# A change to a kernel

A Trainium2 kernel in raw Bass. Each change is traced through the code before it is run; then its result is given, and at the end why.

## The inputs

From the reference program:

~~~python
kernel_name = 'mk_adj_resnorm_d2_adj_r2_a21315'
_drawn_inputs = setup_inputs
def setup_inputs(seed: int=0):
    np.random.seed(seed)
    _w = jnp.asarray
    def _rec_inputs():
        import jax
        import jax.numpy as jnp
        _gk = jax.random.key(seed)
        x = -0.000929 + 1 * jax.random.normal(jax.random.fold_in(_gk, 1), (4096, 128), jnp.float32)
        _a = jax.random.bernoulli(jax.random.fold_in(_gk, 2), 0.000976562, (4096, 4096))
        _af = _a.astype(jnp.float32)
        adj = _af
        return (x, adj)
    x, adj = _rec_inputs()
    def _L0_gnn_setup():
        import jax, jax.numpy as jnp
        import numpy as np
        N, D = (4096, 128)
        EDGE_PROB = 0.005
        COS_EPS = 1e-08
        key = jax.random.key(seed)
        kx, ka = jax.random.split(key)
        x = jax.random.normal(kx, (N, D), dtype=jnp.float32)
        adj = (jax.random.uniform(ka, (N, N)) < EDGE_PROB).astype(jnp.float32)
        return {'t': jnp.float32(0.0), 'x': x, 'adj': adj, 'alpha': jnp.float32(0.5), 'beta': jnp.float32(1.0)}
    _L0_gnn_all = _L0_gnn_setup()
    _L0_gnn_in = {k: v for k, v in _L0_gnn_all.items() if k in ('t', 'alpha', 'beta')}
    del _L0_gnn_all
    def _L1_gnn_setup():
        import jax, jax.numpy as jnp
        import numpy as np
        N = 8192
        IN_DIM = 128
        OUT_DIM = 128
        key = jax.random.key(seed)
        k1, k2, k3 = jax.random.split(key, 3)
        X = jax.random.normal(k1, (N, IN_DIM), dtype=jnp.float32)
        adjm = jax.random.uniform(k2, (N, N), dtype=jnp.float32)
        stdv = float(np.sqrt(2.0 / (IN_DIM + OUT_DIM)))
        weights = jax.random.uniform(k3, (IN_DIM, OUT_DIM), dtype=jnp.float32, minval=-stdv, maxval=stdv)
        return {'X': X, 'adjm': adjm, 'weights': weights}
    _L1_gnn_all = _L1_gnn_setup()
    _L1_gnn_in = {k: v for k, v in _L1_gnn_all.items() if k in ('weights',)}
    del _L1_gnn_all
    return {'x': x, 'adj': adj, 'L0_gnn_t': _L0_gnn_in['t'], 'L0_gnn_alpha': _L0_gnn_in['alpha'], 'L0_gnn_beta': _L0_gnn_in['beta'], 'L1_gnn_weights': _L1_gnn_in['weights']}
def setup_inputs(seed=0):
    import zlib
    import numpy as np
    out = dict(_drawn_inputs(seed))
    spreads = {}
    factors = {}
    for name, (base, spread) in spreads.items():
        noise = np.random.default_rng([zlib.crc32(name.encode()), seed]).standard_normal(out[name].shape)
        drawn = base * np.exp(spread * noise) if base else spread * noise
        out[name] = jnp.asarray(drawn.astype(out[name].dtype))
    for name, factor in factors.items():
        out[name] = (out[name] * factor).astype(out[name].dtype)
    return out
~~~

## The kernel

This version passes the check below. Parts that the changes do not touch are left out, as marked.

~~~python
from contextlib import ExitStack
import concourse.bass as bass
from concourse import mybir
ALU = mybir.AluOpType
ACT = mybir.ActivationFunctionType
AX = mybir.AxisListType
F32 = mybir.dt.float32
F16 = mybir.dt.float16
F8 = mybir.dt.float8e4
U8 = mybir.dt.uint8
U32 = mybir.dt.uint32
I32 = mybir.dt.int32
P = 128
K = 4
BANK = 512
BYTE_ONE = 64
BYTE_F8 = 2.0
XN_SCALE = 64.0
E_SCALE = 4096.0
X_SCALE = 4096.0
W_SCALE = 128.0
LN_EPS = 1e-5
MIN_NORM = 1e-8
LOWEST = -3.0e38
def two_layer_gnn(nc, x, adj, alpha, beta, weights, out):
    N, D = x.shape
    R = N // P
    B = R // K
    CH = 1024
    C = N // CH
    TC = CH // P
    H = N // BANK
    TH = BANK // P
    LAG = 3
    TB = 4
    EXP_ORDER = (2, 3, 0, 1)
    ATTEND_ORDER = (0, 4, 1, 5, 2, 6, 3, 7)
    X_ORDER = (0, 2, 1, 3)
    G = 4
    assert D == P and C == 4 and H == 8 and R == 32 and B == 8
    with ExitStack() as ctx:
        def sb(name, shape, dt):
            return ctx.enter_context(nc.sbuf_tensor(name, shape, dt))
        def psum(name, shape, dt):
            return ctx.enter_context(nc.psum_tensor(name, shape, dt))
        def sem(name):
            return ctx.enter_context(nc.semaphore(name))
        packT = sb("packT", [P, R, CH // K], U32)
        stage = sb("stage", [P, G, N // K], U32)
# ... lines 50 to 52 left out
        x_parts = sb("x_parts", [P, R, 2 * D], F16)
# ... lines 54 to 56 left out
        scores = sb("scores", [P, 2, N], F32)
        u = sb("u", [P, R, D], F32)
        eT_parts = sb("eT_parts", [P, TB, 2, BANK], F16)
        e_parts = sb("e_parts", [P, 2, 2, CH], F16)
        eTx = sb("eTx", [P, 2, 2, 2 * TC, P], F16)
        ident = sb("ident", [P, P], F32)
        col = sb("col", [P, 30], F32)
        packed = sb("packed", [P, 2, CH // K], U32)
        norm = sb("norm", [P, R], F32)
# ... lines 66 to 73 left out
        def c(n):
            return col[:, n:n + 1]
        alpha_c, beta_c, e_alpha, sigma, u_scale, abs_beta = (c(n) for n in range(6))
        neg_max = [c(6), c(29)]
        total, r_total, gain = (c(n) for n in range(7, 10))
# ... lines 79 to 87 left out
        ps_e = psum("ps_e", [P, 4, BANK], F32)
        ps_acc = psum("ps_acc", [P, BANK], F32)
        ps_at = psum("ps_at", [P, BANK], F32)
        x_loaded = [sem(f"x_loaded{q}") for q in range(C)]
# ... lines 92 to 107 left out
        sign_done = sem("sign_done")
# ... lines 109 to 120 left out
        u_init = sem("u_init")
        cast_done = sem("cast_done")
        pack_step = sem("pack_step")
        packed_done = sem("packed_done")
        adj_turned = sem("adj_turned")
# ... lines 126 to 130 left out
        e_turned = sem("e_turned")
        e_hi = sem("e_hi")
        e_lo = sem("e_lo")
        ex_hi = sem("ex_hi")
        ex_lo = sem("ex_lo")
        ex_turned = [sem(f"ex_turned{n}") for n in range(2)]
        attn_part = sem("attn_part")
        u_half = sem("u_half")
        attn_read = sem("attn_read")
        total_done = sem("total_done")
        deg_done = sem("deg_done")
        deg_root = sem("deg_root")
        dis_done = sem("dis_done")
# ... lines 144 to 176 left out
        attn_ps = [ps_acc[:, :], ps_e[:, 3, :]]
# ... lines 178 to 182 left out
        words = [adj_bytes[:, q, :].bitcast(U32).rearrange("p (i w) -> p i w", i=C) for q in range(2)]
        packed_f = [packed[:, q, :].bitcast(F32) for q in range(2)]
        stage8 = [stage[:, n, :].bitcast(F8).rearrange("p (b i k) -> p b i k", b=B, k=K) for n in range(G)]
        def score_bank(h, start):
            return ps_e[:, h - 2 if h < 4 else h - 4, :] if start and h % 4 >= 2 else ps_s[:, h % 2, :]
        block = ctx.enter_context(nc.Block())
        @block.sync
        def _(sp):
            sp.dma_start(x_b[:, 0:2, :], x_v[:, 0:2, :]).then_inc(x_loaded[0], 16)
            sp.dma_start(alpha_c, alpha.rearrange("(a o) -> a o", o=1).to_broadcast([P, 1])).then_inc(small_loaded, 16)
            sp.dma_start(beta_c, beta.rearrange("(a o) -> a o", o=1).to_broadcast([P, 1])).then_inc(small_loaded, 16)
            for q in range(1, C):
                sp.dma_start(x_b[:, 2 * q:2 * q + 2, :], x_v[:, 2 * q:2 * q + 2, :]).then_inc(x_loaded[q], 16)
            sp.dma_start(wts_early, weights).then_inc(w_loaded, 16)
            def land_piece(b, k, i):
                sp.dma_start(land[:, i, :], adj_v[b, k, :, i * CH:(i + 1) * CH]).then_inc(land_full[i], 16)
            def turn_ex(r, q, n):
                sp.wait_ge(ex_lo, 2 * r + (n + 1))
                sp.dma_start_transpose(eTx[:, q, n, :, :],
                                       e_parts[:, n, :, :].rearrange("p a j -> p (a j)")).wait_op(
                                           x_loaded[0], 16, "sem-ge").then_inc(ex_turned[n], 16)
            for i in range(C):
                land_piece(0, 0, i)
            for k in range(1, K):
                for i in range(C):
                    sp.wait_ge(cast_done, (k - 1) * C + i + 1)
                    land_piece(0, k, i)
                    if k == K - 1 and i == 1:
                        turn_ex(0, 0, 1)
                if k == K - 2:
                    turn_ex(0, 0, 0)
                if k == K - 1:
                    turn_ex(1, 1, 0)
            with sp.Fori(1, B) as b:
                for k in range(K):
                    r, q = b * K + (k - 3), (k + 1) % 2
                    for i in range(C):
                        sp.wait_ge(cast_done, b * (K * C) + ((k - 1) * C + i + 1))
                        land_piece(b, k, i)
                        if i == 1:
                            turn_ex(r, q, 1)
                    turn_ex(r + 1, 1 - q, 0)
            for r in (R - 3, R - 2, R - 1):
                turn_ex(r, r % 2, 1)
                if r < R - 1:
                    turn_ex(r + 1, (r + 1) % 2, 0)
            sp.wait_ge(e_turned, R * TB)
            sp.wait_ge(ex_lo, 2 * R)
            sp.dma_start(wts, weights).then_inc(w_loaded, 16)
            with sp.Fori(0, B - 1) as b:
                sp.wait_ge(out_done, b * K + K)
                sp.dma_start(out_v[b], u_b[:, b, :]).then_inc(out_stored, 16)
            for part, r in ((slice(0, 3 * D), R - 1), (slice(3 * D, 4 * D), R)):
                sp.wait_ge(out_done, r)
                sp.dma_start(out_v[B - 1, :, part], u_b[:, B - 1, part]).then_inc(out_stored, 16)
            sp.wait_ge(out_stored, 16 * (B + 1))
        @block.gpsimd
        def _(pool):
# ... lines 241 to 245 left out
            def unit_rows(q):
                pool.wait_ge(rnorm_done, q + 1)
                nc.gpsimd.tensor_tensor(
                    early[:, q * CH:(q + 1) * CH].rearrange("p (r d) -> p r d", d=D), x_keep[:, q * TC:(q + 1) * TC, :],
                    norm_r[:, q * TC:(q + 1) * TC].unsqueeze(2).to_broadcast([P, TC, D]),
                    ALU.mult).then_inc(xn_done[q], 1)
            def sign_block(r, q, first=False):
                if not first:
                    pool.wait_ge(s_done, r * H - H)
                nc.gpsimd.tensor_tensor(xn_signed[:, q, :, :], xn_parts[:, :, bass.ds(r * P, P)],
                                        sign_beta.unsqueeze(2).to_broadcast([P, 2, P]), ALU.mult).then_inc(signed, 1)
            def pack(r, q, first=False):
                pool.wait_ge(cast_done, r * C + C)
                if not first:
                    pool.wait_ge(adj_turned, r - 1)
                nc.gpsimd.tensor_tensor(packed[:, q, :], words[q][:, 0, :], words[q][:, 1, :],
                                        ALU.add).then_inc(pack_step, 1)
                pool.wait_ge(pack_step, 2 * r + 1)
                nc.gpsimd.tensor_tensor(packed[:, q, :], packed[:, q, :], words[q][:, 2, :],
                                        ALU.add).then_inc(pack_step, 1)
                pool.wait_ge(pack_step, 2 * r + 2)
                nc.gpsimd.tensor_tensor(packed[:, q, :], packed[:, q, :], words[q][:, 3, :],
                                        ALU.add).then_inc(packed_done, 1)
            def ex_high(r, q, n, first=False):
                pool.wait_ge(exp_done, r * C + (n + 1))
                if not first:
                    pool.wait_ge(ex_turned[n], r * 16)
                nc.gpsimd.tensor_scalar(e_parts[:, n, 0, :], scores[:, q, (n + 2) * CH:(n + 3) * CH], E_SCALE, 1.0,
                                        ALU.mult, ALU.mult).wait_op(sign_done, 1, "sem-ge").then_inc(ex_hi, 1)
            unit_rows(1)
            unit_rows(3)
            pool.wait_ge(sign_done, 1)
            pool.wait_ge(xnt_lo, 1)
            sign_block(0, 0, first=True)
            sign_block(1, 1, first=True)
            pool.wait_ge(scales_done, 1)
            for n, q in enumerate(X_ORDER):
                x_q, u_q = x_keep[:, q * TC:(q + 1) * TC, :], u[:, q * TC:(q + 1) * TC, :]
                x_both = x_parts[:, q * TC:(q + 1) * TC, :]
                nc.gpsimd.tensor_scalar(u_q, x_q, x_up, 1.0, ALU.mult, ALU.mult).then_inc(x_scaled, 1)
                nc.gpsimd.tensor_scalar(x_both[:, :, 0:D], x_q, x_up, 1.0, ALU.mult, ALU.mult).then_inc(x_hi, 1)
                pool.wait_ge(x_scaled, n + 1)
                pool.wait_ge(x_hi, n + 1)
                nc.gpsimd.tensor_tensor(x_both[:, :, D:2 * D], u_q, x_both[:, :, 0:D], ALU.subtract).then_inc(x_lo, 1)
                if n == 0:
                    pack(0, 0, first=True)
                    ex_high(0, 0, 0, first=True)
                    ex_high(0, 0, 1, first=True)
                if n == 2:
                    sign_block(2, 0)
            pack(1, 1, first=True)
            ex_high(1, 1, 0)
            ex_high(1, 1, 1)
            pool.wait_ge(sigma_done, 1)
            for n, q in enumerate(X_ORDER):
                pool.wait_ge(x_lo, n + 1)
                v = u[:, q * TC:(q + 1) * TC, :].rearrange("p r d -> p (r d)")
                nc.gpsimd.tensor_scalar(v, v, u_scale, 1.0, ALU.mult, ALU.mult).then_inc(u_init, 1)
            sign_block(3, 1)
            pack(2, 0)
            ex_high(2, 0, 0)
            ex_high(2, 0, 1)
            with pool.Fori(2, R - 3, 2) as r:
                sign_block(r + 2, 0)
                pack(r + 1, 1)
                ex_high(r + 1, 1, 0)
                ex_high(r + 1, 1, 1)
                sign_block(r + 3, 1)
                pack(r + 2, 0)
                ex_high(r + 2, 0, 0)
                ex_high(r + 2, 0, 1)
            pack(R - 1, 1)
            pool.wait_ge(dis_done, 1)
            for q in range(C):
                y_q = x_keep[:, q * TC:(q + 1) * TC, :]
                nc.gpsimd.tensor_tensor(y_q, y_q, norm_r[:, q * TC:(q + 1) * TC].unsqueeze(2).to_broadcast([P, TC, D]),
                                        ALU.mult).then_inc(y_done, 1)
                pool.wait_ge(y_done, q + 1)
                nc.gpsimd.tensor_scalar(y_parts[:, q * TC:(q + 1) * TC, 0, :], y_q, 1.0, 1.0,
                                        ALU.mult, ALU.mult).then_inc(y_hi, 1)
                if q < 2:
                    ex_high(R - 1, 1, q)
        @block.scalar
        def _(act):
            def squares(q):
                act.wait_ge(x_loaded[q], 16)
                nc.scalar.activation(early[:, q * CH:(q + 1) * CH],
                                     x_keep[:, q * TC:(q + 1) * TC, :].rearrange("p r d -> p (r d)"),
                                     ACT.Square).then_inc(squares_done, 1)
            def block_squares(q):
                act.wait_ge(x_loaded[q], 16)
                for r in range(q * TC, (q + 1) * TC):
                    ins = nc.scalar.activation(early[:, r * P:(r + 1) * P], x_keep[:, r, :], ACT.Square,
# ... lines 339 to 344 left out
            def cast(r, q, i, first=False):
                if not first:
                    act.wait_ge(packed_done, r - 1)
                act.wait_ge(land_full[i], r * 16 + 16)
                nc.scalar.activation(adj_bytes[:, q, i * CH:(i + 1) * CH], land[:, i, :], ACT.Copy,
                                     scale=float(BYTE_ONE >> i), accum_out=deg[:, i, bass.ds(r, 1)]).then_inc(cast_done, 1)
# ... lines 351 to 367 left out
            act.wait_ge(small_loaded, 32)
            nc.scalar.activation(e_alpha, alpha_c, ACT.Exp, scale=-1.0).then_inc(alpha_exp, 1)
            act.wait_ge(scales_done, 1)
            cast(1, 1, 1, first=True)
            def exps(r, q, i):
                if i == EXP_ORDER[0]:
                    act.wait_ge(max_done, r + 1)
                piece = scores[:, q, i * CH:(i + 1) * CH]
                nc.scalar.activation(piece, piece, ACT.Exp, bias=neg_max[q], scale=abs_beta,
                                     accum_out=csum[:, q, i:i + 1]).then_inc(exp_done, 1)
            def e_high(r, b, start=False):
                act.wait_ge(e_turned, r * TB + (b + 1))
                if not start:
                    act.wait_ge(attn_part, r * H + (ATTEND_ORDER.index(b) + 1 - H))
                nc.scalar.activation(eT_parts[:, b, 0, :], ps_e[:, b % 2, :], ACT.Copy,
                                     scale=E_SCALE).then_inc(e_hi, 1)
            def row(r, q, start=False):
                for h in range(H):
                    if h % 2 == 0:
                        e_high(r, h // 2, start)
                    if h < C:
                        cast(r + 2, q, h)
                    else:
                        exps(r + 1, 1 - q, EXP_ORDER[h - C])
            exps(0, 0, 2)
            cast(1, 1, 2, first=True)
            exps(0, 0, 3)
            exps(0, 0, 0)
            cast(1, 1, 3, first=True)
            exps(0, 0, 1)
            row(0, 0, start=True)
            row(1, 1)
            with act.Fori(2, R - 3, 2) as r:
                row(r, 0)
                row(r + 1, 1)
            e_high(R - 2, 0)
            act.wait_ge(deg_done, 1)
            nc.scalar.activation(dis[:, :], dis[:, :], ACT.Sqrt).then_inc(deg_root, 1)
            e_high(R - 2, 1)
            nc.scalar.activation(table_loads[1], eps_c, ACT.Exp)
            for h in range(C, H):
                if h % 2 == 0:
                    e_high(R - 2, h // 2)
                exps(R - 1, 1, EXP_ORDER[h - C])
            for b in range(TB):
                e_high(R - 1, b)
                if b == 0:
                    nc.scalar.activation(table_loads[2], eps_c, ACT.Sqrt)
            def root(r, q, base):
                act.wait_ge(var_done, r + (base + 1))
                nc.scalar.activation(std[:, q:q + 1], var[q], ACT.Sqrt, bias=eps_c).then_inc(std_done, 1)
            def turned_out(r, n):
                act.wait_ge(x1_done, r + 1)
                nc.scalar.activation(u[:, r, :], x1_now[:, n, :], ACT.Copy).then_inc(x1_kept, 1)
                act.wait_ge(x1_turned, r + 1)
                nc.scalar.activation(x1t[:, n % 2, :], ps_s[:, n % 2, 0:P], ACT.Copy).then_inc(x1t_done, 1)
            def xw_high(r, n):
                act.wait_ge(xw_done, r + 1)
# ... lines 426 to 442 left out
            def sum_high(r, n):
                act.wait_ge(rows_done, r + (R + 1))
                nc.scalar.activation(summed[:, n % 2, :], ps_e[:, n, 0:D], ACT.Copy, scale=w_down).then_inc(hi_scaled, 1)
# ... lines 446 to 455 left out
        def _(dve):
# ... lines 457 to 478 left out
            def unit_rows(q):
                dve.wait_ge(rnorm_done, q + 1)
                nc.vector.tensor_tensor(
                    early[:, q * CH:(q + 1) * CH].rearrange("p (r d) -> p r d", d=D), x_keep[:, q * TC:(q + 1) * TC, :],
                    norm_r[:, q * TC:(q + 1) * TC].unsqueeze(2).to_broadcast([P, TC, D]),
                    ALU.mult).then_inc(xn_done[q], 1)
# ... lines 485 to 519 left out
            def store_adj(r):
                dve.wait_ge(adj_turned, r + 1)
                nc.vector.tensor_copy(packT[:, r, :], ps_at[:, 0:CH // K].bitcast(U32)).then_inc(adj_stored, 1)
            def mask(r, q, h, start=False):
                dve.wait_ge(s_done, r * H + (h + 1))
                if not start and h < TB:
                    dve.wait_ge(e_turned, r * TB + (h + 1 - 2 * TB))
                if not start and h >= TB:
                    dve.wait_ge(ex_lo, 2 * r + (h // 2 - 1 - 4))
                dve.wait_ge(cast_done, r * C + (h // 2 + 1))
                o = h * BANK
                nc.vector.tensor_tensor_reduce(
                    scores[:, q, o:o + BANK].rearrange("p (k q) -> p k q", k=K),
                    score_bank(h, r == 0 if start else False).rearrange("p (k q) -> p k q", k=K),
                    adj_bytes[:, q, o:o + BANK].rearrange("p (q k) -> p k q", k=K),
                    1.0 / (XN_SCALE * XN_SCALE * (BYTE_ONE >> (h // 2))), LOWEST, ALU.mult, ALU.max, cmax[:, q, h:h + 1]
                ).wait_op(sign_done, 1, "sem-ge").then_inc(scores_done, 1)
            def row_max(r, q):
                dve.wait_ge(scores_done, r * H + H)
                nc.vector.tensor_reduce(top, cmax[:, q, :], AX.X, ALU.max, negate=True).then_inc(top_done, 1)
                dve.wait_ge(top_done, r + 1)
                nc.vector.tensor_scalar(neg_max[q], top, abs_beta, None, ALU.mult).then_inc(max_done, 1)
            def e_low(r, b):
                dve.wait_ge(e_hi, r * TB + (b + 1))
                nc.vector.scalar_tensor_tensor(eT_parts[:, b, 1, :], ps_e[:, b % 2, :], E_SCALE,
                                               eT_parts[:, b, 0, :], ALU.mult, ALU.subtract).then_inc(e_lo, 1)
            def ex_low(r, q, n):
                dve.wait_ge(ex_hi, 2 * r + (n + 1))
                nc.vector.scalar_tensor_tensor(e_parts[:, n, 1, :], scores[:, q, (n + 2) * CH:(n + 3) * CH], E_SCALE,
                                               e_parts[:, n, 0, :], ALU.mult, ALU.subtract).then_inc(ex_lo, 1)
            def attn_add(r, q):
                dve.wait_ge(attn_part, r * H + H)
                dve.wait_ge(total_done, 3 * r + 3)
                nc.vector.scalar_tensor_tensor(u[:, r, :], attn_ps[q][:, 0:D], gain, u[:, r, :],
                                               ALU.mult, ALU.add).then_inc(u_half, 1)
                dve.wait_ge(u_half, r + 1)
                nc.vector.scalar_tensor_tensor(u[:, r, :], attn_ps[q][:, D:2 * D], gain, u[:, r, :],
                                               ALU.mult, ALU.add).then_inc(attn_read, 1)
            def total_step(r, q, n, start=False):
                if n == 0:
                    dve.wait_ge(exp_done, r * C + C)
                    ins = nc.vector.tensor_reduce(total, csum[:, q, :], AX.X, ALU.add)
                elif n == 1:
                    dve.wait_ge(total_done, 3 * r + 1)
                    ins = nc.vector.reciprocal(r_total, total)
                else:
                    dve.wait_ge(total_done, 3 * r + 2)
                    if not start:
                        dve.wait_ge(attn_read, r)
                    ins = nc.vector.tensor_scalar(gain, r_total, attn_scale, None, ALU.mult)
                ins.then_inc(total_done, 1)
# ... lines 571 to 586 left out
            def stage_block(r, n, pieces=range(C)):
                for i in pieces:
                    nc.vector.tensor_scalar(stage[:, n, i * CH // K:(i + 1) * CH // K], packT[:, r, :], i,
                                            BYTE_ONE * 0x01010101, ALU.logical_shift_left,
                                            ALU.bitwise_and).then_inc(staged, 1)
            def degrees(n):
                if n < C - 1:
                    link(nc.vector.scalar_tensor_tensor(dis[:, :], deg[:, n + 1, :], float(2 << n),
                                                        dis[:, :] if n else deg[:, 0, :], ALU.mult, ALU.add))
                if n == C - 2:
                    nc.vector.tensor_scalar(dis[:, :], dis[:, :], 1.0 / BYTE_ONE, 1.0,
                                            ALU.mult, ALU.max).then_inc(deg_done, 1)
                if n == C - 1:
                    dve.wait_ge(deg_root, 1)
                    link(nc.vector.reciprocal(dis[:, :], dis[:, :]))
                    nc.vector.tensor_scalar(norm_r[:, :], dis[:, :], x_up, None, ALU.mult).then_inc(dis_done, 1)
                    nc.vector.tensor_scalar(dis_out[:, :], dis[:, :], dif_scale, None, ALU.mult).then_inc(dis_done, 1)
            def y_low(q):
                dve.wait_ge(y_hi, q + 1)
                nc.vector.tensor_tensor(y_parts[:, q * TC:(q + 1) * TC, 1, :], x_keep[:, q * TC:(q + 1) * TC, :],
                                        y_parts[:, q * TC:(q + 1) * TC, 0, :], ALU.subtract).then_inc(y_lo, 1)
            def row(r, q, start=False, second=False, last_two=False):
                for h in range(H):
                    if last_two and h == 0:
                        degrees(0)
                        degrees(1)
                        degrees(2)
                    if last_two and h == 2:
                        degrees(3)
                    if h < C:
                        mask(r + 1, 1 - q, h + C, start)
                    elif not last_two:
                        mask(r + 2, q, h - C)
                    if last_two and h in (4, 5):
                        stage_block(0, 0, ((0, 1), (2, 3))[h % 2])
                    if h % 2 == 0:
                        e_low(r, h // 2)
                    if h == 1:
                        ex_low(r, q, 1)
                    if h == 3:
                        row_max(r + 1, 1 - q)
                    if h == 5 and not start:
                        if second:
                            dve.wait_ge(u_init, C)
                        attn_add(r - 1, 1 - q)
                    if h == 6:
                        store_adj(r)
                    if last_two and h == 6:
                        y_low(0)
                    if h == 7:
                        ex_low(r + 1, 1 - q, 0)
                    if last_two and h == 7:
                        stage_block(1, 1, (0, 1))
                    if h in (3, 4, 6):
                        total_step(r, q, (3, 4, 6).index(h), start)
            row(0, 0, start=True)
            row(1, 1, second=True)
            with dve.Fori(2, R - 3, 2) as r:
                row(r, 0)
                row(r + 1, 1)
            dve.wait_ge(cast_done, C * R)
            row(R - 2, 0, last_two=True)
            dve.wait_ge(adj_stored, R - 1)
            for h in range(H):
                if h % 2 == 0:
                    e_low(R - 1, h // 2)
                if h == 1:
                    ex_low(R - 1, 1, 1)
                if h in (0, 2, 4):
                    y_low(h // 2 + 1)
                if h == 0:
                    stage_block(1, 1, (2, 3))
                if h == 5:
                    attn_add(R - 2, 0)
                    store_adj(R - 1)
                    stage_block(2, 2)
                if h in (3, 4, 6):
                    total_step(R - 1, 1, (3, 4, 6).index(h))
            stage_block(3, 3)
            attn_add(R - 1, 1)
            dve.wait_ge(dis_done, 2)
            dve.wait_ge(adj_stored, R)
            def spread(r, q, base):
                dve.wait_ge(relu_done if base else sums_read, r + 1)
                nc.vector.bn_stats(stats[:, :], u[:, r, :]).wait_op(sign_done, 1, "sem-ge").then_inc(bn_done, 1)
                dve.wait_ge(bn_done, r + (base + 1))
                nc.vector.bn_aggr(mv[:, q, :], stats[:, :]).wait_op(sign_done, 1, "sem-ge").then_inc(var_done, 1)
            def head0(r, n, first=False):
                ps = sum_ps[n] if first else ps_e[:, n, :]
                nc.vector.scalar_tensor_tensor(u[:, r, :], ps[:, 0:D], dis_out[:, bass.ds(r, 1)], u[:, r, :],
# ... lines 677 to 739 left out
        def _(pe):
            pe.wait_ge(ident_done, 1)
            def keep_busy(n):
                for _ in range(n):
                    nc.tensor.matmul(ps_acc[:, 0:P], ident[:, :], ident[:, :], start=True, stop=True)
# ... lines 745 to 763 left out
            def turn_adj(r, q, first=False):
                if first:
                    pe.wait_ge(scales_done, 1)
                else:
                    pe.wait_ge(adj_stored, r)
                pe.wait_ge(packed_done, r + 1)
                for n in range(CH // K // P):
                    ins = nc.tensor.transpose(ps_at[:, n * P:(n + 1) * P], packed_f[q][:, n * P:(n + 1) * P],
                                              ident[:, :])
                ins.then_inc(adj_turned, 1)
            def cosines(r, q, h, start=False):
# ... lines 775 to 783 left out
                for part, other in ((0, 0), (0, 1), (1, 0)):
                    ins = nc.tensor.matmul(score_bank(h, start), xn_signed[:, q, part, :], xn_parts[:, other, o:o + BANK],
                                           start=(part == 0 and other == 0), stop=(part == 1))
                ins.then_inc(s_done, 1)
            def turn_e(r, q, b, start=False):
                if b % 2 == 0:
                    pe.wait_ge(exp_done, r * C + (EXP_ORDER.index(b // 2) + 1))
                if not (start and b < 2):
                    pe.wait_ge(e_lo, r * TB + (b - 1))
                for n in range(TH):
                    t = TH * b + n
                    ins = nc.tensor.transpose(ps_e[:, b % 2, n * P:(n + 1) * P], scores[:, q, t * P:(t + 1) * P],
                                              ident[:, :])
                ins.then_inc(e_turned, 1)
            def attend(r, q, k, start=False, early=False):
                b = ATTEND_ORDER[k]
                if b < TB:
                    pe.wait_ge(e_lo, r * TB + (b + 1))
                else:
                    pe.wait_ge(ex_turned[b // 2 - 2], r * 16 + 16)
                if k == 0 and not early:
                    pe.wait_ge(attn_read, r - 1)
                if start:
                    pe.wait_ge(x_lo, X_ORDER.index(b // 2) + 1)
                for n in range(TH):
                    t = TH * b + n
                    if b < TB:
                        hi, lo = (eT_parts[:, b, a, n * P:(n + 1) * P] for a in range(2))
                    else:
                        hi, lo = (eTx[:, q, b // 2 - 2, a * TC + t % TC, :] for a in range(2))
                    nc.tensor.matmul(attn_ps[q][:, 0:2 * D], hi, x_parts[:, t, :],
                                     start=(k == 0 and n == 0), stop=(k == H - 1 and n == TH - 1),
                                     skip_group_check=True)
                    ins = nc.tensor.matmul(attn_ps[q][:, 0:D], lo, x_parts[:, t, 0:D],
                                           start=False, stop=(k == H - 1 and n == TH - 1), skip_group_check=True)
                ins.then_inc(attn_part, 1)
            y_tiles = [y_parts[:, t, :, :] for t in range(R)]
            xw_tiles = [x_parts[:, t, :] for t in range(R)]
            def sums(r, i):
# ... lines 823 to 829 left out
                if i == C - 1:
                    ins.then_inc(rows_done, 1)
            def row(r, q, start=False, left=2, second=False):
                for h in range(H):
                    if h % 2 == 0:
                        turn_e(r, q, h // 2, start)
                    if h == 1:
                        turn_adj(r, q, start)
                    if h < C and left >= 1:
                        cosines(r + 1, 1 - q, h + C)
                    elif h >= C and left >= 2:
                        cosines(r + 2, q, h - C)
                    if h >= LAG:
                        attend(r, q, h - LAG, start, start or second)
                    elif not start:
                        attend(r - 1, 1 - q, h + H - LAG, second)
                    if left == 0 and h >= 1:
                        sums((h - 1) % 2, (h - 1) // 2)
# ... lines 848 to 920 left out
_INS = ["x", "adj", "L0_gnn_alpha", "L0_gnn_beta", "L1_gnn_weights"]
def kernel(**inputs):
# ... lines 923 to 928 left out
    for name in _INS:
        a = _np.ascontiguousarray(inputs[name])
        arrays[f"in_{name}"] = a
        args.append(nc.dram_tensor(f"in_{name}", a.shape, _mybir.dt.from_np(a.dtype), kind="ExternalInput").ap())
    res = nc.dram_tensor("out_0", (4096, 128), _mybir.dt.float32, kind="ExternalOutput").ap()
# ... lines 934 to 937 left out
~~~

## The check

Each version is built for the chip and then run in the instruction-level simulator with its race detector on. The run must end, and the outputs must be finite and agree with the reference within bounds. A version can fail by a data race, a semaphore race, a deadlock, NaN or inf, wrong values, a read of memory that it has not written, or a refusal by the build. The simulator fills memory that was never written with NaN and refuses most reads of bytes that still belong to an earlier tile.

## Change 1, to the kernel above

~~~diff
--- before.py
+++ after.py
@@ -32,10 +32,14 @@
     H = N // BANK
     TH = BANK // P
     LAG = 3
-    TB = 4
-    EXP_ORDER = (2, 3, 0, 1)
-    ATTEND_ORDER = (0, 4, 1, 5, 2, 6, 3, 7)
-    X_ORDER = (0, 2, 1, 3)
+    TB = 3
+    EXP_ORDER = (2, 3, 1, 0)
+    TURN_ORDER = (2, 0, 1)
+    ATTEND_ORDER = (2, 4, 5, 0, 6, 1, 7, 3)
+    X_ORDER = (1, 2, 0, 3)
+    DMA_BANKS = ((4, 5), (6, 7), (3,))
+    DMA_PIECE = {4: 0, 5: 0, 6: 1, 7: 1, 3: 2}
+    X = len(DMA_BANKS)
     G = 4
     assert D == P and C == 4 and H == 8 and R == 32 and B == 8
     with ExitStack() as ctx:
@@ -57,8 +61,9 @@
         scores = sb("scores", [P, 2, N], F32)
         u = sb("u", [P, R, D], F32)
         eT_parts = sb("eT_parts", [P, TB, 2, BANK], F16)
-        e_parts = sb("e_parts", [P, 2, 2, CH], F16)
+        e_parts = sb("e_parts", [P, 5, 2, BANK], F16)
         eTx = sb("eTx", [P, 2, 2, 2 * TC, P], F16)
+        attn_sb = sb("attn_sb", [P, 2 * D], F32)
         ident = sb("ident", [P, P], F32)
         col = sb("col", [P, 30], F32)
         packed = sb("packed", [P, 2, CH // K], U32)
@@ -133,10 +138,11 @@
         e_lo = sem("e_lo")
         ex_hi = sem("ex_hi")
         ex_lo = sem("ex_lo")
-        ex_turned = [sem(f"ex_turned{n}") for n in range(2)]
+        ex_turned = [sem(f"ex_turned{n}") for n in range(X)]
         attn_part = sem("attn_part")
-        u_half = sem("u_half")
         attn_read = sem("attn_read")
+        attn_half = sem("attn_half")
+        attn_added = sem("attn_added")
         total_done = sem("total_done")
         deg_done = sem("deg_done")
         deg_root = sem("deg_root")
@@ -183,6 +189,14 @@
         words = [adj_bytes[:, q, :].bitcast(U32).rearrange("p (i w) -> p i w", i=C) for q in range(2)]
         packed_f = [packed[:, q, :].bitcast(F32) for q in range(2)]
         stage8 = [stage[:, n, :].bitcast(F8).rearrange("p (b i k) -> p b i k", b=B, k=K) for n in range(G)]
+        ex_tiles = [[eTx[:, q, 0, :, :], eTx[:, q, 1, :, :],
+                     stage[:, G - 1, q * (BANK // 1):(q + 1) * (BANK // 1)].bitcast(F16).rearrange(
+                         "p (t i) -> p t i", i=P)] for q in range(2)]
+        ex_parts = [e_parts[:, 0:2, :, :].rearrange("p n a j -> p (n a j)").rearrange("p (a j) -> p a j", a=2),
+                    e_parts[:, 2:4, :, :].rearrange("p n a j -> p (n a j)").rearrange("p (a j) -> p a j", a=2),
+                    e_parts[:, 4, :, :]]
+        def ex_from(q, n):
+            return scores[:, q, DMA_BANKS[n][0] * BANK:(DMA_BANKS[n][-1] + 1) * BANK]
         def score_bank(h, start):
             return ps_e[:, h - 2 if h < 4 else h - 4, :] if start and h % 4 >= 2 else ps_s[:, h % 2, :]
         block = ctx.enter_context(nc.Block())
@@ -197,18 +211,17 @@
             def land_piece(b, k, i):
                 sp.dma_start(land[:, i, :], adj_v[b, k, :, i * CH:(i + 1) * CH]).then_inc(land_full[i], 16)
             def turn_ex(r, q, n):
-                sp.wait_ge(ex_lo, 2 * r + (n + 1))
-                sp.dma_start_transpose(eTx[:, q, n, :, :],
-                                       e_parts[:, n, :, :].rearrange("p a j -> p (a j)")).wait_op(
-                                           x_loaded[0], 16, "sem-ge").then_inc(ex_turned[n], 16)
+                sp.wait_ge(ex_lo, X * r + (n + 1))
+                sp.dma_start_transpose(ex_tiles[q][n], ex_parts[n].rearrange("p a j -> p (a j)")).wait_op(
+                    x_loaded[0], 16, "sem-ge").then_inc(ex_turned[n], 16)
             for i in range(C):
                 land_piece(0, 0, i)
             for k in range(1, K):
                 for i in range(C):
                     sp.wait_ge(cast_done, (k - 1) * C + i + 1)
                     land_piece(0, k, i)
-                    if k == K - 1 and i == 1:
-                        turn_ex(0, 0, 1)
+                    if k == K - 1 and i in (1, 2):
+                        turn_ex(0, 0, i)
                 if k == K - 2:
                     turn_ex(0, 0, 0)
                 if k == K - 1:
@@ -219,15 +232,16 @@
                     for i in range(C):
                         sp.wait_ge(cast_done, b * (K * C) + ((k - 1) * C + i + 1))
                         land_piece(b, k, i)
-                        if i == 1:
-                            turn_ex(r, q, 1)
+                        if i in (1, 2):
+                            turn_ex(r, q, i)
                     turn_ex(r + 1, 1 - q, 0)
             for r in (R - 3, R - 2, R - 1):
                 turn_ex(r, r % 2, 1)
+                turn_ex(r, r % 2, 2)
                 if r < R - 1:
                     turn_ex(r + 1, (r + 1) % 2, 0)
             sp.wait_ge(e_turned, R * TB)
-            sp.wait_ge(ex_lo, 2 * R)
+            sp.wait_ge(ex_lo, X * R)
             sp.dma_start(wts, weights).then_inc(w_loaded, 16)
             with sp.Fori(0, B - 1) as b:
                 sp.wait_ge(out_done, b * K + K)
@@ -270,8 +284,15 @@
                 pool.wait_ge(exp_done, r * C + (n + 1))
                 if not first:
                     pool.wait_ge(ex_turned[n], r * 16)
-                nc.gpsimd.tensor_scalar(e_parts[:, n, 0, :], scores[:, q, (n + 2) * CH:(n + 3) * CH], E_SCALE, 1.0,
+                nc.gpsimd.tensor_scalar(ex_parts[n][:, 0, :], ex_from(q, n), E_SCALE, 1.0,
                                         ALU.mult, ALU.mult).wait_op(sign_done, 1, "sem-ge").then_inc(ex_hi, 1)
+            def attn_add(r):
+                pool.wait_ge(attn_read, r + 1)
+                nc.gpsimd.tensor_tensor(u[:, bass.ds(r, 1), :], u[:, bass.ds(r, 1), :], attn_sb[:, 0:D].unsqueeze(1),
+                                        ALU.add).then_inc(attn_half, 1)
+                pool.wait_ge(attn_half, r + 1)
+                nc.gpsimd.tensor_tensor(u[:, bass.ds(r, 1), :], u[:, bass.ds(r, 1), :], attn_sb[:, D:2 * D].unsqueeze(1),
+                                        ALU.add).then_inc(attn_added, 1)
             unit_rows(1)
             unit_rows(3)
             pool.wait_ge(sign_done, 1)
@@ -291,29 +312,40 @@
                     pack(0, 0, first=True)
                     ex_high(0, 0, 0, first=True)
                     ex_high(0, 0, 1, first=True)
+                    ex_high(0, 0, 2, first=True)
                 if n == 2:
                     sign_block(2, 0)
             pack(1, 1, first=True)
             ex_high(1, 1, 0)
             ex_high(1, 1, 1)
+            ex_high(1, 1, 2)
             pool.wait_ge(sigma_done, 1)
             for n, q in enumerate(X_ORDER):
                 pool.wait_ge(x_lo, n + 1)
                 v = u[:, q * TC:(q + 1) * TC, :].rearrange("p r d -> p (r d)")
                 nc.gpsimd.tensor_scalar(v, v, u_scale, 1.0, ALU.mult, ALU.mult).then_inc(u_init, 1)
+            pool.wait_ge(u_init, C)
             sign_block(3, 1)
             pack(2, 0)
+            attn_add(0)
             ex_high(2, 0, 0)
             ex_high(2, 0, 1)
+            ex_high(2, 0, 2)
             with pool.Fori(2, R - 3, 2) as r:
                 sign_block(r + 2, 0)
                 pack(r + 1, 1)
+                attn_add(r - 1)
                 ex_high(r + 1, 1, 0)
                 ex_high(r + 1, 1, 1)
+                ex_high(r + 1, 1, 2)
                 sign_block(r + 3, 1)
                 pack(r + 2, 0)
+                attn_add(r)
                 ex_high(r + 2, 0, 0)
                 ex_high(r + 2, 0, 1)
+                ex_high(r + 2, 0, 2)
+            pack(R - 1, 1)
+            attn_add(R - 3)
             pack(R - 1, 1)
             pool.wait_ge(dis_done, 1)
             for q in range(C):
@@ -323,8 +355,10 @@
                 pool.wait_ge(y_done, q + 1)
                 nc.gpsimd.tensor_scalar(y_parts[:, q * TC:(q + 1) * TC, 0, :], y_q, 1.0, 1.0,
                                         ALU.mult, ALU.mult).then_inc(y_hi, 1)
-                if q < 2:
+                if q < X:
                     ex_high(R - 1, 1, q)
+            attn_add(R - 2)
+            attn_add(R - 1)
         @block.scalar
         def _(act):
             def squares(q):
@@ -375,28 +409,37 @@
                 piece = scores[:, q, i * CH:(i + 1) * CH]
                 nc.scalar.activation(piece, piece, ACT.Exp, bias=neg_max[q], scale=abs_beta,
                                      accum_out=csum[:, q, i:i + 1]).then_inc(exp_done, 1)
-            def e_high(r, b, start=False):
-                act.wait_ge(e_turned, r * TB + (b + 1))
+            def e_high(r, n, start=False):
+                act.wait_ge(e_turned, r * TB + (n + 1))
                 if not start:
-                    act.wait_ge(attn_part, r * H + (ATTEND_ORDER.index(b) + 1 - H))
-                nc.scalar.activation(eT_parts[:, b, 0, :], ps_e[:, b % 2, :], ACT.Copy,
+                    act.wait_ge(attn_part, r * H + (ATTEND_ORDER.index(TURN_ORDER[n]) + 1 - H))
+                nc.scalar.activation(eT_parts[:, n, 0, :], ps_e[:, n, :], ACT.Copy,
                                      scale=E_SCALE).then_inc(e_hi, 1)
-            def row(r, q, start=False):
+            def attn_out(r, q, first=False):
+                act.wait_ge(attn_part, r * H + H)
+                act.wait_ge(total_done, 3 * r + 3)
+                if not first:
+                    act.wait_ge(attn_added, r)
+                nc.scalar.activation(attn_sb[:, :], attn_ps[q][:, 0:2 * D], ACT.Copy,
+                                     scale=gain).then_inc(attn_read, 1)
+            def row(r, q, start=False, second=False):
                 for h in range(H):
-                    if h % 2 == 0:
+                    if h in (0, 2, 4):
                         e_high(r, h // 2, start)
                     if h < C:
                         cast(r + 2, q, h)
                     else:
                         exps(r + 1, 1 - q, EXP_ORDER[h - C])
+                    if h == C - 1 and not start:
+                        attn_out(r - 1, 1 - q, second)
             exps(0, 0, 2)
             cast(1, 1, 2, first=True)
             exps(0, 0, 3)
+            exps(0, 0, 1)
+            cast(1, 1, 3, first=True)
             exps(0, 0, 0)
-            cast(1, 1, 3, first=True)
-            exps(0, 0, 1)
             row(0, 0, start=True)
-            row(1, 1)
+            row(1, 1, second=True)
             with act.Fori(2, R - 3, 2) as r:
                 row(r, 0)
                 row(r + 1, 1)
@@ -405,14 +448,17 @@
             nc.scalar.activation(dis[:, :], dis[:, :], ACT.Sqrt).then_inc(deg_root, 1)
             e_high(R - 2, 1)
             nc.scalar.activation(table_loads[1], eps_c, ACT.Exp)
+            attn_out(R - 3, 1)
             for h in range(C, H):
-                if h % 2 == 0:
-                    e_high(R - 2, h // 2)
+                if h == C:
+                    e_high(R - 2, 2)
                 exps(R - 1, 1, EXP_ORDER[h - C])
             for b in range(TB):
                 e_high(R - 1, b)
                 if b == 0:
                     nc.scalar.activation(table_loads[2], eps_c, ACT.Sqrt)
+            attn_out(R - 2, 0)
+            attn_out(R - 1, 1)
             def root(r, q, base):
                 act.wait_ge(var_done, r + (base + 1))
                 nc.scalar.activation(std[:, q:q + 1], var[q], ACT.Sqrt, bias=eps_c).then_inc(std_done, 1)
@@ -522,10 +568,10 @@
                 nc.vector.tensor_copy(packT[:, r, :], ps_at[:, 0:CH // K].bitcast(U32)).then_inc(adj_stored, 1)
             def mask(r, q, h, start=False):
                 dve.wait_ge(s_done, r * H + (h + 1))
-                if not start and h < TB:
-                    dve.wait_ge(e_turned, r * TB + (h + 1 - 2 * TB))
-                if not start and h >= TB:
-                    dve.wait_ge(ex_lo, 2 * r + (h // 2 - 1 - 4))
+                if not start and h in TURN_ORDER:
+                    dve.wait_ge(e_turned, r * TB + (TURN_ORDER.index(h) + 1 - 2 * TB))
+                if not start and h in DMA_PIECE:
+                    dve.wait_ge(ex_lo, r * X + (DMA_PIECE[h] + 1 - 2 * X))
                 dve.wait_ge(cast_done, r * C + (h // 2 + 1))
                 o = h * BANK
                 nc.vector.tensor_tensor_reduce(
@@ -539,22 +585,14 @@
                 nc.vector.tensor_reduce(top, cmax[:, q, :], AX.X, ALU.max, negate=True).then_inc(top_done, 1)
                 dve.wait_ge(top_done, r + 1)
                 nc.vector.tensor_scalar(neg_max[q], top, abs_beta, None, ALU.mult).then_inc(max_done, 1)
-            def e_low(r, b):
-                dve.wait_ge(e_hi, r * TB + (b + 1))
-                nc.vector.scalar_tensor_tensor(eT_parts[:, b, 1, :], ps_e[:, b % 2, :], E_SCALE,
-                                               eT_parts[:, b, 0, :], ALU.mult, ALU.subtract).then_inc(e_lo, 1)
+            def e_low(r, n):
+                dve.wait_ge(e_hi, r * TB + (n + 1))
+                nc.vector.scalar_tensor_tensor(eT_parts[:, n, 1, :], ps_e[:, n, :], E_SCALE,
+                                               eT_parts[:, n, 0, :], ALU.mult, ALU.subtract).then_inc(e_lo, 1)
             def ex_low(r, q, n):
-                dve.wait_ge(ex_hi, 2 * r + (n + 1))
-                nc.vector.scalar_tensor_tensor(e_parts[:, n, 1, :], scores[:, q, (n + 2) * CH:(n + 3) * CH], E_SCALE,
-                                               e_parts[:, n, 0, :], ALU.mult, ALU.subtract).then_inc(ex_lo, 1)
-            def attn_add(r, q):
-                dve.wait_ge(attn_part, r * H + H)
-                dve.wait_ge(total_done, 3 * r + 3)
-                nc.vector.scalar_tensor_tensor(u[:, r, :], attn_ps[q][:, 0:D], gain, u[:, r, :],
-                                               ALU.mult, ALU.add).then_inc(u_half, 1)
-                dve.wait_ge(u_half, r + 1)
-                nc.vector.scalar_tensor_tensor(u[:, r, :], attn_ps[q][:, D:2 * D], gain, u[:, r, :],
-                                               ALU.mult, ALU.add).then_inc(attn_read, 1)
+                dve.wait_ge(ex_hi, X * r + (n + 1))
+                nc.vector.scalar_tensor_tensor(ex_parts[n][:, 1, :], ex_from(q, n), E_SCALE,
+                                               ex_parts[n][:, 0, :], ALU.mult, ALU.subtract).then_inc(ex_lo, 1)
             def total_step(r, q, n, start=False):
                 if n == 0:
                     dve.wait_ge(exp_done, r * C + C)
@@ -605,7 +643,7 @@
                 dve.wait_ge(y_hi, q + 1)
                 nc.vector.tensor_tensor(y_parts[:, q * TC:(q + 1) * TC, 1, :], x_keep[:, q * TC:(q + 1) * TC, :],
                                         y_parts[:, q * TC:(q + 1) * TC, 0, :], ALU.subtract).then_inc(y_lo, 1)
-            def row(r, q, start=False, second=False, last_two=False):
+            def row(r, q, start=False, last_two=False):
                 for h in range(H):
                     if last_two and h == 0:
                         degrees(0)
@@ -619,16 +657,12 @@
                         mask(r + 2, q, h - C)
                     if last_two and h in (4, 5):
                         stage_block(0, 0, ((0, 1), (2, 3))[h % 2])
-                    if h % 2 == 0:
+                    if h in (0, 2, 4):
                         e_low(r, h // 2)
-                    if h == 1:
-                        ex_low(r, q, 1)
+                    if h in (1, 3):
+                        ex_low(r, q, (h + 1) // 2)
                     if h == 3:
                         row_max(r + 1, 1 - q)
-                    if h == 5 and not start:
-                        if second:
-                            dve.wait_ge(u_init, C)
-                        attn_add(r - 1, 1 - q)
                     if h == 6:
                         store_adj(r)
                     if last_two and h == 6:
@@ -640,7 +674,7 @@
                     if h in (3, 4, 6):
                         total_step(r, q, (3, 4, 6).index(h), start)
             row(0, 0, start=True)
-            row(1, 1, second=True)
+            row(1, 1)
             with dve.Fori(2, R - 3, 2) as r:
                 row(r, 0)
                 row(r + 1, 1)
@@ -648,22 +682,21 @@
             row(R - 2, 0, last_two=True)
             dve.wait_ge(adj_stored, R - 1)
             for h in range(H):
-                if h % 2 == 0:
+                if h in (0, 2, 4):
                     e_low(R - 1, h // 2)
-                if h == 1:
-                    ex_low(R - 1, 1, 1)
+                if h in (1, 3):
+                    ex_low(R - 1, 1, (h + 1) // 2)
                 if h in (0, 2, 4):
                     y_low(h // 2 + 1)
                 if h == 0:
                     stage_block(1, 1, (2, 3))
                 if h == 5:
-                    attn_add(R - 2, 0)
                     store_adj(R - 1)
                     stage_block(2, 2)
                 if h in (3, 4, 6):
                     total_step(R - 1, 1, (3, 4, 6).index(h))
+            dve.wait_ge(attn_added, R)
             stage_block(3, 3)
-            attn_add(R - 1, 1)
             dve.wait_ge(dis_done, 2)
             dve.wait_ge(adj_stored, R)
             def spread(r, q, base):
@@ -785,37 +818,38 @@
                     ins = nc.tensor.matmul(score_bank(h, start), xn_signed[:, q, part, :], xn_parts[:, other, o:o + BANK],
                                            start=(part == 0 and other == 0), stop=(part == 1))
                 ins.then_inc(s_done, 1)
-            def turn_e(r, q, b, start=False):
-                if b % 2 == 0:
+            def turn_e(r, q, n, start=False):
+                b = TURN_ORDER[n]
+                if n < 2:
                     pe.wait_ge(exp_done, r * C + (EXP_ORDER.index(b // 2) + 1))
-                if not (start and b < 2):
-                    pe.wait_ge(e_lo, r * TB + (b - 1))
-                for n in range(TH):
-                    t = TH * b + n
-                    ins = nc.tensor.transpose(ps_e[:, b % 2, n * P:(n + 1) * P], scores[:, q, t * P:(t + 1) * P],
+                if not start:
+                    pe.wait_ge(e_lo, r * TB + (n + 1 - TB))
+                for i in range(TH):
+                    t = TH * b + i
+                    ins = nc.tensor.transpose(ps_e[:, n, i * P:(i + 1) * P], scores[:, q, t * P:(t + 1) * P],
                                               ident[:, :])
                 ins.then_inc(e_turned, 1)
             def attend(r, q, k, start=False, early=False):
                 b = ATTEND_ORDER[k]
-                if b < TB:
-                    pe.wait_ge(e_lo, r * TB + (b + 1))
+                if b in TURN_ORDER:
+                    pe.wait_ge(e_lo, r * TB + (TURN_ORDER.index(b) + 1))
+                    hi, lo = (eT_parts[:, TURN_ORDER.index(b), a, :].rearrange("p (t i) -> p t i", i=P) for a in range(2))
                 else:
-                    pe.wait_ge(ex_turned[b // 2 - 2], r * 16 + 16)
+                    n = DMA_PIECE[b]
+                    pe.wait_ge(ex_turned[n], r * 16 + 16)
+                    width = TH * len(DMA_BANKS[n])
+                    hi, lo = (ex_tiles[q][n][:, a * width + TH * DMA_BANKS[n].index(b):, :] for a in range(2))
                 if k == 0 and not early:
                     pe.wait_ge(attn_read, r - 1)
                 if start:
                     pe.wait_ge(x_lo, X_ORDER.index(b // 2) + 1)
-                for n in range(TH):
-                    t = TH * b + n
-                    if b < TB:
-                        hi, lo = (eT_parts[:, b, a, n * P:(n + 1) * P] for a in range(2))
-                    else:
-                        hi, lo = (eTx[:, q, b // 2 - 2, a * TC + t % TC, :] for a in range(2))
-                    nc.tensor.matmul(attn_ps[q][:, 0:2 * D], hi, x_parts[:, t, :],
-                                     start=(k == 0 and n == 0), stop=(k == H - 1 and n == TH - 1),
+                for i in range(TH):
+                    t = TH * b + i
+                    nc.tensor.matmul(attn_ps[q][:, 0:2 * D], hi[:, i, :], x_parts[:, t, :],
+                                     start=(k == 0 and i == 0), stop=(k == H - 1 and i == TH - 1),
                                      skip_group_check=True)
-                    ins = nc.tensor.matmul(attn_ps[q][:, 0:D], lo, x_parts[:, t, 0:D],
-                                           start=False, stop=(k == H - 1 and n == TH - 1), skip_group_check=True)
+                    ins = nc.tensor.matmul(attn_ps[q][:, 0:D], lo[:, i, :], x_parts[:, t, 0:D],
+                                           start=False, stop=(k == H - 1 and i == TH - 1), skip_group_check=True)
                 ins.then_inc(attn_part, 1)
             y_tiles = [y_parts[:, t, :, :] for t in range(R)]
             xw_tiles = [x_parts[:, t, :] for t in range(R)]
@@ -831,7 +865,7 @@
                     ins.then_inc(rows_done, 1)
             def row(r, q, start=False, left=2, second=False):
                 for h in range(H):
-                    if h % 2 == 0:
+                    if h in (0, 2, 4):
                         turn_e(r, q, h // 2, start)
                     if h == 1:
                         turn_adj(r, q, start)
~~~

### Trace

1. The diff in order, facts only.
- Constants: TB 4→3, new EXP_ORDER, TURN_ORDER, ATTEND_ORDER, X_ORDER, DMA_BANKS, DMA_PIECE, X=3.
- Buffers: `e_parts` becomes [P,5,2,BANK] F16 (8 KiB to 10 KiB per partition); `attn_sb` [P,256] F32 is added (1 KiB). `eT_parts` shrinks with TB from 8 KiB to 6 KiB.
- Semaphores: `ex_turned` becomes three, `u_half` goes, `attn_half` and `attn_added` arrive.
- Views `ex_tiles` (third one in `stage[:, G-1]`), `ex_parts`, `ex_from`.
- SP: three `turn_ex` pieces per row.
- Pool: `ex_high` piece 2, a new `attn_add`, and a tail with `pack(R - 1, 1)`, `attn_add(R - 3)`, then the old `pack(R - 1, 1)`.
- ACT: `attn_out`, with `e_high` on `ps_e[:, n, :]`.
- DVE: `mask` waits, three `ex_low` pieces, `attn_add` removed, a wait on `attn_added`.
- PE: `turn_e` and `attend` re-indexed.

2. Space and shapes. Growth is 2+1−2 = 1 KiB, small. `ex_parts[0]` flattens [2,2,512] to 2048 columns, which transpose into `eTx[:, q, 0]` with 16 tiles. `ex_parts[2]` is 1024 columns for 8 tiles: `stage[:, 3, q*512:(q+1)*512]` is 512 words, hence 1024 F16. `attend` takes hi from tile 0 and lo from tile `width`, which is 8 for two banks and 4 for bank 3. These agree.

3. Is the data ready for each DMA piece? `ex_high` waits `exp_done >= r*C + (n+1)`. With EXP_ORDER (2,3,1,0), n=0 is chunk 2 (banks 4,5), n=1 is chunk 3 (banks 6,7), and n=2 is chunk 1, which holds bank 3. For PE, TURN_ORDER (2,0,1) needs chunk 1 (third) for n=0 and chunk 0 (fourth) for n=1 and n=2; only n<2 waits, and n=2 follows n=1 on PE. Closed by `EXP_ORDER.index(b // 2) + 1`.

4. Start of the chain: can Pool's `attn_add(0)` before `ex_high(2, 0, 0)` lock up? It needs `attn_read` 1 from ACT row 1, h=3. That `attn_out(0)` needs `attn_part` 8 from `attend(0,7)` in PE row 1, h=2, bank 3, so `ex_turned[2] >= 16`. SP issues `turn_ex(0,0,2)` after `cast_done` 11, which ACT's row 0 gives at h=2, and `ex_lo` 3, from DVE row 0 at h=3. No link needs `ex_high(2)`. DVE first wants `ex_hi` 7 at row 1, h=7, later than its `total_step` wait on `attn_read` 1. No cycle here.

5. Middle trip, r=4 on ACT: `attn_out(3)` waits `attn_part` 32, `total_done` 12 and `attn_added` 3. Pool's `attn_add(2)` precedes it, in the loop body with r=2. `attend(r, q, 0)` reuses the PSUM bank of row r−2 and waits `attn_read >= r-1`, so the ACT read of row r−2 is complete. `gain` is rewritten only after `attn_read >= r`. `attn_sb` is overwritten only after `attn_added >= r`. Closed.

6. Banks: `turn_e` now uses `ps_e` 0, 1, 2; `attn_ps[1]` is bank 3. The start-time score bank for h=6 is `ps_e` bank 2. `turn_e(0,0,2)` follows the exponentials of row 0, which follow `max_done`, which follows the masks that read that bank. No collision in the printed lines.

7. The Pool tail. `pool.Fori(2, R - 3, 2)` runs r = 2, 4, …, 28. Its last trip packs rows 29 and 30. Then `pack(31, 1)` runs, `attn_add(29)`, and `pack(31, 1)` again. Is the second call merely idle repetition? Each call has three adds into `packed[:, 1, :]`, two increments of `pack_step` and one of `packed_done`. After the first call `pack_step` is 64 and `packed_done` is 32.

8. Second call, by its waits: `cast_done >= 128` was already met by the first call; `adj_turned >= 30` means `turn_adj(29)` is finished, also already met. Its first add then writes `packed[:, 1, :]` with words 0 plus 1, a partial sum. `pool.wait_ge(pack_step, 63)` and `pool.wait_ge(pack_step, 64)` are already satisfied, so they no longer wait on this call's adds.

9. Who reads that buffer? PE's `turn_adj(31, 1)`: `pe.wait_ge(packed_done, r + 1)` needs 32, which the first call supplies, and `pe.wait_ge(adj_stored, r)` needs 31, from `store_adj(30)`. Its transposes read `packed_f[1]`. The second call would have to wait for `adj_turned >= 32` to come after that read, and PE would need `packed_done >= 33` to come after the write. Neither wait exists.

10. Could another chain order them? From the second call forward, Pool's next signals are `y_done`, `y_hi` and `ex_hi` for row 31. DVE meets `y_hi` in `y_low(0)` at row 30, h=6, but `store_adj(30)` precedes it in the same h, so `adj_stored` 31 does not carry it. PE row 31, h=0 issues `turn_e(31,…,0)`, waiting `exp_done` and `e_lo` 91, and `attend(30,5)`, waiting `e_lo` 93; DVE issues `e_low(30,2)` at h=4, before `y_low`. At h=1 `turn_adj` comes first among the printed calls. ACT's `exps(31, …)` do not wait for Pool past `attn_added` 29. So write-before-read is not established. In reverse, Pool waits only on `attn_read` 30 (`attend(29,7)`, PE row 30), before `turn_adj(31)`. Read-before-write is not established either.

11. Within Pool the second call's second add also reads what its first add writes with no effective wait. The Trainium skill's GPSIMD page says that consecutive Pool instructions are no barrier between cores, though each core serves its own partitions here; the PE conflict does not depend on this.

12. Remaining places. ACT's last `cast` is row 31, waiting `packed_done` 30, so the surplus increment harms no count. `stage_block(3, 3)` overwrites the third `ex_tiles` area after `attn_added` 32, which follows all attends. `attn_out(30)` and `attn_out(31)` have their producers: `attn_added` 30 is the tail's `attn_add(29)`. `sums` and `cosines` are partly left out and are not guessed at.

13. Weighing: slots, counts and start-up hold, and no deadlock shows. The doubled `pack(R - 1, 1)` leaves a Pool write of `packed[:, 1, :]` unordered with PE's transposes of row 31, on every schedule by the semaphores. If they overlapped, wrong adjacency bits would also follow, but the race is met first. The forecast is a data race.

Verdict before the run: it fails with a data race (chance of passing: 4 in 100).

### Result

The version failed with a data race.

~~~text
RaceCondition: Single-core race (core 0)
READ(packed) without proper synchronization with prior op WRITE(packed) which is Pool instruction #308, but this READ is only synchronized with Pool instructions through #306.
Prior Instruction I-583 :  PL TensorTensor wait:S[adj_turned]>=30 out=[dt.uint32@packed_set+256:[[512, 128], [1, 256]]] in=[dt.uint32@adj_bytes_set+1024:[[2048, 128], [1, 256]], dt.uint32@adj_bytes_set+1280:[[2048, 128], [1, 256]]] op=AluOpType.add  update:S[pack_step]++1
Current Instruction I-585 :  PL TensorTensor wait:S[pack_step]>=63 out=[dt.uint32@packed_set+256:[[512, 128], [1, 256]]] in=[dt.uint32@packed_set+256:[[512, 128], [1, 256]], dt.uint32@adj_bytes_set+1536:[[2048, 128], [1, 256]]] op=AluOpType.add  update:S[pack_step]++1
~~~

## Trying a fix

Steps 7, 8 and 11 found it: I-583 and I-585 are the repeated `pack(R - 1, 1)`; `pack_step>=63` is already met, so the read at I-585 is ordered only through #306, short of write #308. One call must go; removing the second also clears the conflict with `turn_adj`.

~~~diff
--- before.py
+++ after.py
@@ -347,5 +347,4 @@
             pack(R - 1, 1)
             attn_add(R - 3)
-            pack(R - 1, 1)
             pool.wait_ge(dis_done, 1)
             for q in range(C):
~~~

With one call per row, `pack_step` ends at 64 and `packed_done` at 32, and each wait counts its own call's adds. The remaining call keeps the loop's order, a pack and then `attn_add(R - 3)`. The tail still reaches `attn_added` 32, so no deadlock shows in the printed lines. The risk lies in left-out lines: the banks of `sums` in row 31 against `ps_e` bank 2, and earlier users of `stage`. A pass is likelier. Chance of passing: 83 in 100.

The patched version passed the check.

The run confirms that one `pack` for row 31 is enough for the check, with all three DMA pieces and Pool's `attn_add` kept; the patched version was not run on a chip. The one deletion removes both conflicts, so the pass does not show whether the check would also have reported the one with `turn_adj`. The deletion cures the fault, since the surplus writes are gone. It adds no order, gives up no part of the change, and the printed lines show no other doubled call.

## Why change 1 failed

The deciding rule is in the code: `pool.wait_ge(pack_step, 2 * r + 1)` orders a call's second add after its first only if the call finds `pack_step` at `2 * r`. Before the change each row was packed once, so every call met its own count.

The reported pair covers the same 128 partitions in both instructions, so by the Trainium skill's GPSIMD page each core reads what it wrote itself; no two cores share partitions, and whether that read could be stale there is not settled. The doubled call also rewrites `packed` with partial sums unordered with PE's `turn_adj`, which could harm a chip if they overlapped (not run).

The trace in hindsight. Steps 7 and 8 decided it, and they hold. The reported pair is the one in step 11, "reads what its first add writes with no effective wait". Step 13 instead ranked the `packed` conflict with PE as the finding. That second conflict is read from the printed waits on `packed_done` 32 and `adj_stored` 31, but PE's calls of `row` are among the left-out lines and the result does not show it; the patched version, with one call, does not have it. The pass also answers the doubts about slots, start-up and deadlock in steps 2 to 6 for the simulator. The reported pair lies wholly in printed lines. The tiles that step 2 gives for `attend` are those of the first bank of each piece; banks 5 and 7 start `TH` tiles further on, which does not change the finding.

To carry over. When a change repeats a call whose waits compare a running semaphore with thresholds computed from the row number, recount the semaphore at the second entry: thresholds the first call already reached no longer order the second call's own steps.
